# A change to a kernel

A Trainium2 kernel in raw Bass. Each change is traced through the code before it is run; then its result is given, and at the end why.

## The inputs

From the reference program:

~~~python
kernel_name = 'mk_gnn_ffn_d1_gnn_r8_111f4b'
~~~

The reference program's inputs, by name, type and shape:

~~~text
x: float32 [1250, 512]
src: int32 [20000]
dst: int32 [20000]
edge_attr_512: float32 [20000, 512]
L0_gnn_W1: float32 [512, 512]
L0_gnn_b1: float32 [512]
L0_gnn_W2: float32 [512, 512]
L0_gnn_b2: float32 [512]
L0_gnn_gamma: float32 [512]
L0_gnn_beta: float32 [512]
L0_ffn_router_w: float32 [8, 512]
L0_ffn_w_gate: float32 [8, 512, 1024]
L0_ffn_w_up: float32 [8, 512, 1024]
L0_ffn_w_down: float32 [8, 1024, 512]
~~~

## The kernel

This version passes the check below. Parts that the changes do not touch are left out, as marked.

~~~python
from contextlib import ExitStack
import concourse.bass as bass
from concourse import mybir
F32 = mybir.dt.float32
F32R = mybir.dt.float32r
F16 = mybir.dt.float16
I32 = mybir.dt.int32
ALU = mybir.AluOpType
ACT = mybir.ActivationFunctionType
AX = mybir.AxisListType
P = 128
BANK = 512
EPS = 1e-5
FAR = -3.0e38
def gnn_moe_program(nc, x, src, dst, edge_attr, W1, b1, W2, b2, gamma, beta,
                    router_w, w_gate, w_up, w_down, out):
    N, D = x.shape
    E = src.shape[0]
    NX, _, H = w_gate.shape
    NT = -(-N // P)
    LASTN = N - (NT - 1) * P
    NP = NT * P
    KD, KH = D // P, H // P
    J = 4
    STEP = P * J
    NFULL = E // STEP
    TAILP = E - NFULL * STEP
    NSTEP = NFULL + 1
    RING = 5
    ROUNDS = NSTEP // RING
    assert NSTEP % RING == 0 and 0 < TAILP <= P
    SLOTS = (2 * N + NX * P) // P
    SURE = -(-2 * N // P)
    CHUNKS = [(0, BANK), (BANK, BANK), (2 * BANK, NP - 2 * BANK)]
    NC = len(CHUNKS)
    EARLY = CHUNKS[0][1] // P
    LATER = [(EARLY + (NT - EARLY) * m // (KD - 1), EARLY + (NT - EARLY) * (m + 1) // (KD - 1))
             for m in range(KD - 1)]
    TURNED = (3, 4, 7, 2)
    NOWHERE = 2048
    GROUPS = [(0, 3), (3, 6), (6, 9), (9, NT)]
    HALF = NT // 2
    GUC, DC = KD, 2
    PIECE = 2 * H
    SRING = 3
# ... lines 46 to 48 left out
    RROWS = 8
    assert (GUC + DC) % SRING == 0 and PIECE == KH // DC * D
    xn_dram = nc.dram_tensor("xn_rows", [N, D], F32, kind="Internal").ap()
    x2_dram = nc.dram_tensor("x2_rows", [NP, D], F32, kind="Internal").ap()
    sum_dram = nc.dram_tensor("sum_rows", [NP + P, D], F32, kind="Internal").ap()
    with ExitStack() as ctx:
        def sb(name, shape, dt=F32):
            return ctx.enter_context(nc.sbuf_tensor(name, shape, dt))
        def sem(name):
            return ctx.enter_context(nc.semaphore(name))
        KB = 1024
        base = -(-nc.sbuf_base // 64) * 64
        O_XN, O_AGG, O_RAW, O_G = 20 * KB, 40 * KB, 60 * KB, 84 * KB
        ctx.enter_context(nc.sbuf_tensor("arena", [P, 188 * KB + 64], mybir.dt.uint8))
        def at(name, offset, shape, dt=F32):
            return nc.alloc_sbuf_tensor_at(name, [P, *shape], dt, offset=base + offset)
# ... lines 65 to 74 left out
        raw = at("raw", O_RAW, [SRING, PIECE])
# ... lines 76 to 83 left out
        W1_h, W2_h, W2_l = (at(n, O_G + (80 + 8 * i) * KB, [KD, D], F32R)
                            for i, n in enumerate(("W1_h", "W2_h", "W2_l")))
        W1_l = at("W1_l", O_RAW, [KD, D], F32R)
        x2T = at("x2T", O_AGG, [4, KD, P])
        hot = at("hot", O_G + 72 * KB, [2 * NT, P], F16)
        slotE = at("slotE", O_G + 77 * KB, [2 * NT, SLOTS], F16)
        slotB = at("slotB", O_AGG + 8 * KB, [2 * NT, SLOTS], F16)
        slotW = at("slotW", O_AGG + 16 * KB, [2 * NT, 3, SLOTS], F16)
        def pieces(name, *places):
            return [at(f"{name}{i}", O_G + k * KB, [PIECE], F32R) for i, k in enumerate(places)]
# ... lines 94 to 97 left out
        before = sb("before", [P, P], F16)
        ones = sb("ones", [P, P], F16)
        node = sb("node", [P, NP], F16)
# ... lines 101 to 103 left out
        valid = sb("valid", [P, NT])
# ... lines 105 to 124 left out
        L = sb("L", [P, NT, NX])
# ... lines 126 to 130 left out
        M = sb("M", [P, NT, NX], F16)
# ... lines 132 to 134 left out
        w12 = sb("w12", [P, 2, NT])
        wt = sb("wt", [P, 3, NT])
        cnt_i = sb("cnt_i", [P, 2, NX], I32)
        tiles = sb("tiles", [P, NX])
        first = sb("first", [P, NX + 1])
        last_i = sb("last_i", [1, 1], I32)
        cmp7 = sb("cmp7", [1, 2, SLOTS, NX - 1], F16)
        tile_f = sb("tile_f", [1, 3, SLOTS])
        tile_v = sb("tile_v", [1, 3, SLOTS], I32)
# ... lines 144 to 150 left out
        nobody = sb("nobody", [P, 1])
        unused = sb("unused", [P, SLOTS])
        target = sb("target", [P, SLOTS], I32)
        w_rest = sb("w_rest", [P, 2, 2 * NT])
        w_part = sb("w_part", [P, 3, 2 * NT], F16)
        w_sum = sb("w_sum", [P, SLOTS])
        w_slot = sb("w_slot", [P, SLOTS])
        ps = ctx.enter_context(nc.psum_tensor("ps", [P, 8, BANK], F32))
        def sems(names):
            return [sem(n) for n in names.split()]
        s_const, s_padx, s_padids, s_zero, s_fill = sems("s_const s_padx s_padids s_zero s_fill")
        s_xin = [sem(f"s_xin{g}") for g in range(len(GROUPS))]
        s_var, s_std, s_shift, s_xna, s_xnv, s_xnd = sems("s_var s_std s_shift s_xna s_xnv s_xnd")
        s_agg0, s_xnt, s_xntc = sems("s_agg0 s_xnt s_xntc")
        s_ids, s_idf, s_span, s_tps, s_idx, s_spanv = sems("s_ids s_idf s_span s_tps s_idx s_spanv")
        s_vec, s_w12, s_w12h, s_w12l, s_dve = sems("s_vec s_w12 s_w12h s_w12l s_dve")
        s_ea = [sem(f"s_ea{r}") for r in range(RING)]
        s_xg = [sem(f"s_xg{r}") for r in range(RING)]
        s_idxc, s_idxr, s_sum, s_msg, s_step = sems("s_idxc s_idxr s_sum s_msg s_step")
        s_hot, s_seg, s_acc, s_agg = sems("s_hot s_seg s_acc s_agg")
        s_tr, s_trh, s_trl = sems("s_tr s_trh s_trl")
        s_l1, s_u, s_uh, s_ul, s_l2, s_l2c = sems("s_l1 s_u s_uh s_ul s_l2 s_l2c")
# ... lines 173 to 176 left out
        s_d, s_ex, s_M, s_rank = sems("s_d s_ex s_M s_rank")
        s_tab, s_hotr, s_slot, s_sloti = sems("s_tab s_hotr s_slot s_sloti")
# ... lines 179 to 183 left out
        s_target, s_wparts, s_wslot = sems("s_target s_wparts s_wslot")
        block = ctx.enter_context(nc.Block())
        def xrows(ap, a, b):
            return ap[a * P:b * P, :].rearrange("(c p) d -> p c d", p=P)
        def row_tile(n):
            return nc.s_assert_within(n, 0, SLOTS, skip_runtime_bounds_check_because="at most SLOTS tiles")
        def normed(engine, g, b):
            engine.wait_ge(s_xna, g + 1)
            engine.wait_ge(s_xnv, b - (g + 1))
        @block.sync
        def _(sp):
            for g, (a, b) in enumerate(GROUPS):
                if b < NT:
                    sp.dma_start(x_sb[:, a:b, :], xrows(x, a, b)).then_inc(s_xin[g], 16)
                else:
                    sp.wait_ge(s_padx, 1)
                    sp.dma_start(x_sb[0:LASTN, NT - 1, :], x[(NT - 1) * P:N, :]).then_inc(s_xin[g], 16)
            sp.wait_ge(s_ids, 64)
            def load_edges(g, r):
                sp.dma_start(ea[:, r, :, :],
                             edge_attr[bass.ds(g * STEP, STEP), :].rearrange("(p j) d -> p j d", j=J)
                             ).then_inc(s_ea[r], 16)
            AHEAD = 2
            for r in range(RING):
                if r == AHEAD:
                    sp.wait_ge(s_xnd, 16 * len(GROUPS))
                load_edges(r, r)
            with sp.Fori(1, ROUNDS - 1) as i:
                for r in range(RING):
                    g = i * RING + r
                    sp.wait_ge(s_step, g - RING + 1)
                    load_edges(g, r)
            for r in range(RING):
                g = NSTEP - RING + r
                sp.wait_ge(s_step, g - RING + 1)
                if g < NFULL:
                    load_edges(g, r)
                else:
                    sp.dma_start(ea[0:TAILP, r, 0, :], edge_attr[g * STEP:E, :]).then_inc(s_ea[r], 16)
            def load_gu(e, k):
                for half, w in enumerate((w_gate, w_up)):
                    sp.dma_start(raw[:, k % SRING, half * H:(half + 1) * H], w[e, k * P:(k + 1) * P, :]
                                 ).then_inc(s_raw[k % SRING], 16)
            def load_dn(e, c):
                r = (GUC + c) % SRING
                kk = KH // DC
                for half in (0, 1):
                    k0 = c * kk + half * kk // 2
                    sp.dma_start(raw[:, r, half * H:(half + 1) * H].rearrange("p (k d) -> p k d", d=D),
                                 w_down[e, k0 * P:(k0 + kk // 2) * P, :].rearrange("(k p) d -> p k d", p=P)
                                 ).then_inc(s_raw[r], 16)
            sp.wait_ge(s_w12l, 2)
            load_gu(0, 1)
            sp.wait_ge(s_ul, NC * KD)
            load_gu(0, 2)
            sp.wait_ge(s_l1, NC * KD)
            load_gu(0, 0)
            def rest(e):
                sp.wait_ge(s_gul, e * GUC + 1)
                load_gu(e, 3)
                for c in range(DC):
                    sp.wait_ge(s_gul, e * GUC + (c + 2))
                    load_dn(e, c)
            rest(0)
            with sp.Fori(1, NX) as e:
                sp.wait_ge(s_gul, e * GUC)
                load_gu(e, 0)
                for k in (1, 2):
                    sp.wait_ge(s_dnl, e * DC - DC + k)
                    load_gu(e, k)
                rest(e)
            sp.wait_ge(s_all, 1)
            most = N // 16 * 16
            sp.dma_start(out[0:most, :].rearrange("(a r) d -> a (r d)", a=16),
                         sum_dram[0:most, :].rearrange("(a r) d -> a (r d)", a=16)).then_inc(s_outd, 16)
            sp.dma_start(out[most:N, :], sum_dram[most:N, :]).then_inc(s_outd, 16)
            sp.wait_ge(s_outd, 32)
        @block.gpsimd
        def _(pool):
# ... lines 263 to 275 left out
            def gathers(g, count, r, parts=P, width=J):
                pool.tensor_copy(idx[:, r, :], srcT[:, bass.ds(g, 1), :].rearrange("p a j -> p (a j)")
                                 ).then_inc(s_idxc, 1)
                pool.wait_ge(s_idxc, count)
                pool.sem_inc(s_idxr, 1)
                for j in range(width):
                    pool.indirect_dma_start(xg[0:parts, r, j, :], None, xn_dram[:, :],
                                            bass.IndirectOffsetOnAxis(ap=idx[0:parts, r, j:j + 1], axis=0)
                                            ).then_inc(s_xg[r], 16)
# ... lines 285 to 302 left out
            def rows_of(n):
                pool.indirect_dma_start(rows[:, n % RROWS, :], None, x2_dram[:, :],
                                        bass.IndirectOffsetOnAxis(ap=slot_i[:, n:n + 1], axis=0)
                                        ).then_inc(s_rows, 16)
                pool.wait_ge(s_rows, 16 * (n + 1))
                pool.sem_inc(s_rrdy, 1)
            def add_results(n):
                pool.wait_ge(s_ysb, n + 2)
                pool.wait_ge(s_added, 16 * (n + 1))
                pool.indirect_dma_start(sum_dram[:, :], bass.IndirectOffsetOnAxis(ap=target[:, n:n + 1], axis=0),
                                        y_sb[:, :], None, compute_op=ALU.add).then_inc(s_added, 16)
            for n in range(RROWS):
                rows_of(n)
            pool.dma_start(sum_dram[NP:NP + P, :], y_sb[:, :]).then_inc(s_added, 16)
            pool.wait_ge(s_sum0, 32)
            pool.wait_ge(s_target, 1)
            for n in range(SLOTS):
                if n < SURE:
# ... lines 321 to 331 left out
        def _(act):
# ... lines 333 to 340 left out
            for t, v in enumerate((b1, b2, gamma, beta)):
                act.dma_start(vecs[t * KD:(t + 1) * KD, :], v.rearrange("(k p) -> k p", p=P)).then_inc(s_vec, 16)
            act.dma_start(rw[:, :], router_w[:, :]).then_inc(s_vec, 16)
            for g, (a, b) in enumerate(GROUPS):
                act.wait_ge(s_var, g + 1)
# ... lines 346 to 348 left out
                               scale=rstd[:, a:a + 1]).then_inc(s_xna, 1)
                normed(act, g, b)
                if b < NT:
                    act.dma_start(xrows(xn_dram, a, b), xn[:, a:b, :]).then_inc(s_xnd, 16)
                else:
                    act.dma_start(xn_dram[(NT - 1) * P:N, :], xn[0:LASTN, NT - 1, :]).then_inc(s_xnd, 16)
            for i, w in enumerate((W1, W2)):
                act.dma_start(raw[:, i, :].rearrange("p (k d) -> p k d", k=KD), w.rearrange("(k p) d -> p k d", p=P)
                              ).then_inc(s_w12, 16)
            act.wait_ge(s_xnd, 16 * len(GROUPS))
            for g, (a, b) in enumerate(GROUPS):
                act.wait_ge(s_agg0, g + 1)
                for c in range(a, b):
                    act.wait_ge(s_xnt, c + 1)
                    act.copy(xnT[:, c, :, :], ps[:, 2 + c % 2, :].rearrange("p (k n) -> p k n", k=KD)
                             ).then_inc(s_xntc, 1)
            act.wait_ge(s_spanv, 1)
            act.wait_ge(s_w12, 32)
            for i, w in enumerate((W1_h, W2_h)):
                act.copy(w[:, :, :], raw[:, i, :].rearrange("p (k d) -> p k d", k=KD)).then_inc(s_w12h, 1)
            def relu(r, count, width=J):
                act.wait_ge(s_sum, count)
                act.activation(ea[:, r, 0:width, :], ea[:, r, 0:width, :], ACT.Relu).then_inc(s_msg, 1)
            with act.Fori(0, ROUNDS - 1) as i:
                for r in range(RING):
                    relu(r, i * RING + (r + 1))
            for r in range(RING):
                g = NSTEP - RING + r
                relu(r, g + 1, J if g < NFULL else 1)
            def aggregate_high(a, b):
                for c in range(a, b):
                    act.wait_ge(s_tr, c + 1)
                    act.copy(hT_h[:, :, c * P:(c + 1) * P],
                             ps[:, TURNED[c % 4], :].rearrange("p (k n) -> p k n", k=KD)).then_inc(s_trh, 1)
            aggregate_high(0, EARLY)
            for n, (lo, w) in enumerate(CHUNKS):
                for m in range(KD):
# ... lines 386 to 393 left out
                    act.wait_ge(s_u, i + 1)
                    act.copy(uT_h[:, n % 2, m, 0:w], u32[:, i % 2, 0:w]).then_inc(s_uh, 1)
            def part_gu(k, e):
                act.wait_ge(s_raw[k % SRING], 32 * (e * 2 + (k // SRING + 1)))
                act.copy(gu_h[k][:, :], raw[:, k % SRING, :]).then_inc(s_guh, 1)
            act.wait_ge(s_l1, NC * KD)
            for k in range(SRING):
# ... lines 401 to 409 left out
            def token(c):
                act.wait_ge(s_x2t, c + 1)
                act.copy(x2T[:, c % 4, :, :], ps[:, 3 + c % 4, :].rearrange("p (k n) -> p k n", k=KD)
                         ).then_inc(s_x2ca, 1)
# ... lines 414 to 430 left out
            act.wait_ge(s_d, 1)
            act.activation(wt[:, 1, :], wt[:, 0, :], ACT.Exp).then_inc(s_ex, 1)
            def part_dn(c, e):
                r = (GUC + c) % SRING
                act.wait_ge(s_raw[r], 32 * (e * 2 + 2))
                act.copy(dn_h[c][:, :], raw[:, r, :]).then_inc(s_dnh, 1)
            def silu(n):
                act.wait_ge(s_gu, n * GUC + GUC)
                act.activation(hid[:, :], ps[:, 0:2, :].rearrange("p a b -> p (a b)"), ACT.Silu).then_inc(s_sig, 1)
            def rows_high(n):
                act.wait_ge(s_rt, n + 1)
                act.copy(rT_h[:, :, :], ps[:, 7, :].rearrange("p (k n) -> p k n", k=KD)).then_inc(s_rh, 1)
            def hidden_high(n):
                for half in (0, 1):
                    act.wait_ge(s_ht, n * 2 + (half + 1))
                    act.copy(hidT_h[:, half * 4:half * 4 + 4, :],
                             ps[:, 4 + half, :].rearrange("p (k n) -> p k n", k=4)).then_inc(s_hh, 1)
# ... lines 448 to 479 left out
        def _(dve):
            chain = [0]
            def fresh(ins):
                chain[0] += 1
                ins.then_inc(s_dve, 1)
            def settled():
                dve.wait_ge(s_dve, chain[0])
            def link(ins):
                fresh(ins)
                settled()
# ... lines 490 to 499 left out
            def moments(c):
                fresh(dve.bn_stats(stats[:, c, :], x_sb[:, c, :]))
            def variances(a, b):
                settled()
                for c in range(a, b):
                    fresh(dve.bn_aggr(mv[:, c, :], stats[:, c, :]))
                settled()
                return dve.tensor_scalar(mv[:, a:b, 1], mv[:, a:b, 1], EPS, None, ALU.add)
            def shifts(a, b):
                link(dve.reciprocal(rstd[:, a:b], rstd[:, a:b]))
                return dve.scalar_tensor_tensor(out=shift[:, a:b], in0=mv[:, a:b, 0], scalar=-1.0,
                                                in1=rstd[:, a:b], op0=ALU.mult, op1=ALU.mult)
# ... lines 512 to 525 left out
            dve.tensor_reduce(span[:, 0:1], ids_f[:, 1, :], AX.X, ALU.min).then_inc(s_span, 1)
            dve.tensor_reduce(span[:, 1:2], ids_f[:, 1, :], AX.X, ALU.max).then_inc(s_span, 1)
            dve.wait_ge(s_const, 5)
            fresh(dve.tensor_copy(node[:, :], node_i[:, :]))
# ... lines 530 to 538 left out
            link(dve.tensor_copy(span_f[:, :, :], span_v[:, :, :]))
            dve.tensor_scalar(span_v[:, :, :], span_f[:, :, :], float(NT - 1), None, ALU.min).then_inc(s_spanv, 1)
            for g, (a, b) in enumerate(GROUPS):
                normed(dve, g, b)
# ... lines 543 to 551 left out
            def add(r, count, width=J):
                dve.wait_ge(s_ea[r], count * 16)
                dve.wait_ge(s_xg[r], count * 16 * J - 16 * (J - width))
                dve.tensor_tensor(ea[:, r, 0:width, :], ea[:, r, 0:width, :], xg[:, r, 0:width, :], ALU.add
                                  ).then_inc(s_sum, 1)
# ... lines 557 to 560 left out
            def accumulate(u):
                k = dve.snap(behind, min_val=0, max_val=NT - 1)
                dve.wait_ge(s_seg, u * J)
                dve.wait_ge(s_acc, u)
                a = agg[:, bass.ds(k, 1), :].rearrange("p a d -> p (a d)")
                b = ps[:, bass.ds((u + 1) % 2, 1), :].rearrange("p a d -> p (a d)")
                dve.tensor_tensor(a, a, b, ALU.add).then_inc(s_acc, 1)
            def segment(g, width=J):
                lo, hi = (dve.value_load(span_v[0:1, k, bass.ds(g, 1)], min_val=0, max_val=NT - 1) for k in (0, 1))
                with dve.Fori(lo, hi + 1) as k:
                    u = dve.snap(unit, min_val=1, max_val=NSTEP * NT)
                    for j in range(width):
                        dve.wait_ge(s_seg, u * J - (J - 1) + j)
                        dve.tensor_tensor(onehot[:, j, :], node[:, bass.ds(k * P, P)],
                                          dstT[:, bass.ds(g, 1), j].broadcast_to([P, P]), ALU.is_equal
                                          ).then_inc(s_hot, J // width)
                    accumulate(u)
                    dve.reg_mov(behind, k)
                    dve.reg_add(unit, unit, 1)
            dve.wait_ge(s_agg0, len(GROUPS))
            add(0, 1)
            add(1, 1)
            for i, (w, h) in enumerate(((W1_l, W1_h), (W2_l, W2_h))):
                dve.wait_ge(s_w12h, i + 1)
                dve.tensor_tensor(w[:, :, :], raw[:, i, :].rearrange("p (k d) -> p k d", k=KD),
                                  h[:, :, :].bitcast(F32), ALU.subtract).then_inc(s_w12l, 1)
            dve.wait_ge(s_spanv, 1)
            with dve.Fori(0, ROUNDS - 1) as i:
                for r in range(RING):
                    segment(i * RING + r)
                    add((r + 2) % RING, i + 1 + (r + 2) // RING)
            for r in range(RING):
                g = NSTEP - RING + r
                segment(g, J if g < NFULL else 1)
                if r + 2 < RING:
                    add(r + 2, ROUNDS, J if g + 2 < NFULL else 1)
            accumulate(dve.snap(unit, min_val=1, max_val=NSTEP * NT + 1))
            products = dve.snap(unit, min_val=1, max_val=NSTEP * NT + 1)
            dve.wait_ge(s_acc, products + 1)
            dve.sem_inc(s_agg, 1)
            def aggregate_low(a, b):
                for c in range(a, b):
                    dve.wait_ge(s_trh, c + 1)
                    dve.tensor_tensor(hT_l[:, :, c * P:(c + 1) * P],
                                      ps[:, TURNED[c % 4], :].rearrange("p (k n) -> p k n", k=KD),
                                      hT_h[:, :, c * P:(c + 1) * P].bitcast(F32), ALU.subtract).then_inc(s_trl, 1)
            def hidden_low(n):
                lo, w = CHUNKS[n]
                for m in range(KD):
                    i = n * KD + m
                    if n == 0 and m < KD - 1:
                        aggregate_low(*LATER[m])
                    dve.wait_ge(s_uh, i + 1)
                    dve.tensor_tensor(uT_l[:, n % 2, m, 0:w], u32[:, i % 2, 0:w],
                                      uT_h[:, n % 2, m, 0:w].bitcast(F32), ALU.subtract).then_inc(s_ul, 1)
            def second(n):
                lo, w = CHUNKS[n]
                for m in range(KD):
                    i = n * KD + m
                    dve.wait_ge(s_l2, i + 1)
                    def tiles_of(a):
                        return a.rearrange("p (c n) -> p c n", n=P)
                    dve.scalar_tensor_tensor(out=tiles_of(oT[:, m, lo:lo + w]), in0=tiles_of(ps[:, i % 2, 0:w]),
                                             scalar=vecT[:, 1, m:m + 1], in1=xnT[:, lo // P:(lo + w) // P, m, :],
                                             op0=ALU.add, op1=ALU.add).then_inc(s_l2c, 1)
                    dve.wait_ge(s_l2c, i + 1)
                    fresh(dve.bn_stats(bst[:, m, n, :], oT[:, m, lo:min(lo + w, N)]))
            aggregate_low(0, EARLY)
            hidden_low(0)
            for n in range(1, NC):
                hidden_low(n)
                second(n - 1)
            second(NC - 1)
            settled()
            for m in range(KD):
                fresh(dve.bn_aggr(bmv[:, m, :], bst[:, m, :, :].rearrange("p n s -> p (n s)")))
            settled()
            dve.tensor_scalar(bmv[:, :, 1], bmv[:, :, 1], EPS, None, ALU.add).then_inc(s_bvar, 1)
            dve.wait_ge(s_bstd, 1)
            link(dve.reciprocal(bsc[:, 0, :], bsc[:, 0, :]))
            link(dve.tensor_tensor(bsc[:, 1, :], bsc[:, 0, :], vecT[:, 2, :], ALU.mult))
            link(dve.tensor_tensor(bsc[:, 0, :], bmv[:, :, 0], bsc[:, 1, :], ALU.mult))
            dve.tensor_tensor(bsc[:, 2, :], vecT[:, 3, :], bsc[:, 0, :], ALU.subtract).then_inc(s_bsc, 1)
            dve.wait_ge(s_bsc, 1)
            for half in (0, 1):
                cols = slice(half * HALF * P, (half + 1) * HALF * P)
                for m in range(KD // 2, KD):
                    dve.tensor_scalar(oT[:, m, cols], oT[:, m, cols], bsc[:, 1, m:m + 1], bsc[:, 2, m:m + 1],
                                      ALU.mult, ALU.add).then_inc(s_bnd, 1)
            for half in (0, 1):
                a, b = half * HALF, (half + 1) * HALF
# ... lines 652 to 660 left out
            for c in X2_DVE:
                dve.tensor_scalar(xn[:, c, :], x_sb[:, c, :], rstd[:, c:c + 1], shift[:, c:c + 1],
                                  ALU.mult, ALU.add).then_inc(s_x2v, 1)
            for c in X2T_DVE:
                dve.wait_ge(s_x2t, c + 1)
                dve.tensor_copy(x2T[:, c % 4, :, :], ps[:, 3 + c % 4, :].rearrange("p (k n) -> p k n", k=KD)
                                ).then_inc(s_x2cv, 1)
            def part_gu(k, e):
                dve.wait_ge(s_guh, e * GUC + (k + 1))
                dve.tensor_tensor(gu_l[k][:, :], raw[:, k % SRING, :], gu_h[k][:, :].bitcast(F32),
                                  ALU.subtract).then_inc(s_gul, 1)
            part_gu(0, 0)
            def spread(v):
                return v.unsqueeze(2).broadcast_to([P, NT, NX])
# ... lines 675 to 677 left out
            for k, (logit, mask) in enumerate(((L, M1), (L2, M2))):
# ... lines 679 to 683 left out
                if k == 0:
                    link(dve.scalar_tensor_tensor(out=L2[:, :, :], in0=M1[:, :, :], scalar=FAR, in1=L[:, :, :],
                                                  op0=ALU.mult, op1=ALU.add))
            dve.tensor_tensor(wt[:, 0, :], v12[:, 1, :], v12[:, 0, :], ALU.subtract).then_inc(s_d, 1)
            fresh(dve.tensor_tensor(M1[:, :, :], M1[:, :, :], spread(valid[:, :]), ALU.mult))
            fresh(dve.tensor_tensor(M2[:, :, :], M2[:, :, :], spread(valid[:, :]), ALU.mult))
            settled()
            dve.tensor_tensor(M[:, :, :], M1[:, :, :], M2[:, :, :], ALU.add).then_inc(s_M, 1)
            part_gu(1, 0)
            dve.wait_ge(s_ex, 1)
            link(dve.tensor_scalar(wt[:, 2, :], wt[:, 1, :], 1.0, None, ALU.add))
            link(dve.reciprocal(w12[:, 0, :], wt[:, 2, :]))
            link(dve.tensor_tensor(w12[:, 1, :], wt[:, 1, :], w12[:, 0, :], ALU.mult))
            link(dve.tensor_tensor(w12[:, :, :], w12[:, :, :], valid[:, :].unsqueeze(1).broadcast_to([P, 2, NT]),
                                   ALU.mult))
            w_all = w12[:, :, :].rearrange("p k c -> p (k c)")
            link(dve.tensor_copy(w_part[:, 0, :], w_all))
            link(dve.tensor_tensor(w_rest[:, 0, :], w_all, w_part[:, 0, :], ALU.subtract))
            link(dve.tensor_scalar(w_part[:, 1, :], w_rest[:, 0, :], 2048.0, None, ALU.mult))
            link(dve.scalar_tensor_tensor(out=w_rest[:, 1, :], in0=w_rest[:, 0, :], scalar=2048.0,
                                          in1=w_part[:, 1, :], op0=ALU.mult, op1=ALU.subtract))
            fresh(dve.tensor_scalar(w_part[:, 2, :], w_rest[:, 1, :], 2048.0, None, ALU.mult))
            dve.wait_ge(s_rank, 1)
            link(dve.tensor_reduce(cnt[:, :], ps[:, 1, 0:NT * NX].rearrange("p (c e) -> p e c", e=NX), AX.X, ALU.add))
            link(dve.tensor_scalar(cnt_i[:, 0, :], cnt[:, :], float(P - 1), None, ALU.add))
            link(dve.tensor_scalar(cnt_i[:, 1, :], cnt_i[:, 0, :], 7, None, ALU.arith_shift_right))
            link(dve.tensor_scalar(tiles[:, :], cnt_i[:, 1, :], 1.0, None, ALU.max))
            for e in range(NX):
# ... lines 712 to 734 left out
                settled()
                dve.tensor_tensor(hot[:, part, :], node[:, 0:P].unsqueeze(1).broadcast_to([P, NT, P]),
                                  ps_f[:, 0, part].unsqueeze(2).broadcast_to([P, NT, P]), ALU.is_equal
                                  ).then_inc(s_hotr, 1)
            dve.wait_ge(s_slot, 1)
            dve.tensor_scalar(slot_i[:, 0:SLOTS], ps[:, 2, 0:SLOTS], -1.0, 0.0, ALU.add, ALU.max).then_inc(s_sloti, 1)
            for i in range(3):
                dve.tensor_tensor(slotW[:, :, i, :], slotE[:, :, :],
                                  w_part[:, i, :].unsqueeze(2).broadcast_to([P, 2 * NT, SLOTS]), ALU.mult
                                  ).then_inc(s_wparts, 1)
            link(dve.tensor_scalar(unused[:, :], ps[:, 2, 0:SLOTS], 0.0, nobody[:, :], ALU.is_equal, ALU.mult))
            dve.scalar_tensor_tensor(out=target[:, :], in0=ps[:, 2, 0:SLOTS], scalar=-1.0, in1=unused[:, :],
                                     op0=ALU.add, op1=ALU.add).then_inc(s_target, 1)
            part_gu(2, 0)
            starts = first[0:1, 1:NX].unsqueeze(1).broadcast_to([1, SLOTS, NX - 1])
            fresh(dve.tensor_tensor(cmp7[:, 0, :, :], node[0:1, 0:SLOTS].unsqueeze(2).broadcast_to([1, SLOTS, NX - 1]),
                                    starts, ALU.is_ge))
            fresh(dve.tensor_tensor(cmp7[:, 1, :, :],
                                    node[0:1, 1:SLOTS + 1].unsqueeze(2).broadcast_to([1, SLOTS, NX - 1]),
                                    starts, ALU.is_equal))
            settled()
            fresh(dve.tensor_reduce(tile_f[:, 0:2, :], cmp7[:, :, :, :], AX.X, ALU.add))
            fresh(dve.tensor_scalar(tile_f[:, 2, :], node[0:1, 0:SLOTS], first[0:1, NX:NX + 1], None, ALU.is_lt))
            settled()
            fresh(dve.tensor_copy(tile_v[:, :, :], tile_f[:, :, :]))
            fresh(dve.tensor_scalar(last_i[:, :], first[0:1, NX:NX + 1], -1.0, None, ALU.add))
            settled()
            dve.sem_inc(s_tab, 1)
            def part_dn(c, e):
                dve.wait_ge(s_dnh, e * DC + (c + 1))
                dve.tensor_tensor(dn_l[c][:, :], raw[:, (GUC + c) % SRING, :], dn_h[c][:, :].bitcast(F32),
                                  ALU.subtract).then_inc(s_dnl, 1)
            def row_copy(n):
                if not isinstance(n, int) or n:
                    dve.wait_ge(s_rt, n)
                dve.wait_ge(s_rrdy, n + 1)
                dve.tensor_scalar(row_cur[:, :], rows[:, bass.ds(n % RROWS, 1), :].rearrange("p a d -> p (a d)"),
                                  1.0, None, ALU.mult).then_inc(s_rcur, 1)
            def rows_low(n):
                dve.wait_ge(s_rh, n + 1)
                dve.tensor_tensor(rT_l[:, :, :], ps[:, 7, :].rearrange("p (k n) -> p k n", k=KD),
                                  rT_h[:, :, :].bitcast(F32), ALU.subtract).then_inc(s_rl, 1)
            def multiply(n):
                dve.wait_ge(s_sig, n + 1)
                dve.tensor_tensor(hid[:, :], hid[:, :], ps[:, 2:4, :].rearrange("p a b -> p (a b)"), ALU.mult
                                  ).then_inc(s_hid, 1)
            def hidden_low_part(n):
                for half in (0, 1):
                    dve.wait_ge(s_hh, n * 2 + (half + 1))
                    a = slice(half * 4, half * 4 + 4)
                    dve.tensor_tensor(hidT_l[:, a, :], ps[:, 4 + half, :].rearrange("p (k n) -> p k n", k=4),
                                      hidT_h[:, a, :].bitcast(F32), ALU.subtract).then_inc(s_hl, 1)
            def result(n):
                dve.wait_ge(s_added, n * 16 + 16)
                dve.wait_ge(s_y, n * DC + DC)
                dve.tensor_scalar(y_sb[:, :], ps[:, 6, :], w_slot[:, bass.ds(n, 1)], None, ALU.mult
                                  ).then_inc(s_ysb, 1)
            row_copy(0)
            rows_low(0)
            part_gu(3, 0)
            row_copy(1)
            dve.wait_ge(s_wslot, 1)
            link(dve.tensor_copy(w_slot[:, :], ps[:, 6, 2 * SLOTS:3 * SLOTS]))
            for i in (1, 0):
                link(dve.scalar_tensor_tensor(out=w_sum[:, :] if i else w_slot[:, :],
                                              in0=w_slot[:, :] if i else w_sum[:, :], scalar=1.0 / 2048,
                                              in1=ps[:, 6, i * SLOTS:(i + 1) * SLOTS], op0=ALU.mult, op1=ALU.add))
            dve.sem_inc(s_ysb, 1)
# ... lines 803 to 831 left out
        def _(pe):
            def turn(bank, c0, source, parts=P):
                cols = source.shape[-1]
                return pe.transpose(ps[0:cols, bank, c0:c0 + parts], source, ident[0:parts, 0:parts])
            def three(outs, left, right, first, last):
                lh, ll = left
                for o, (rh, rl) in zip(outs, right):
                    pe.matmul(o, lh, rh, start=first, stop=False, skip_group_check=True)
                for o, (rh, rl) in zip(outs, right):
                    pe.matmul(o, lh, rl, start=False, stop=False, skip_group_check=True)
                for o, (rh, rl) in zip(outs, right):
                    ins = pe.matmul(o, ll, rh, start=False, stop=last, skip_group_check=True)
                return ins
# ... lines 845 to 853 left out
            last.then_inc(s_tps, 1)
            pe.wait_ge(s_vec, 80)
            turn(7, 0, vecs[:, :], 4 * KD)
            for k in range(KD):
# ... lines 858 to 870 left out
            def segment(g, r, count, width=J):
                lo, hi = (pe.value_load(span_v[0:1, k, bass.ds(g, 1)], min_val=0, max_val=NT - 1) for k in (0, 1))
                with pe.Fori(lo, hi + 1) as k:
                    u = pe.snap(unit, min_val=1, max_val=NSTEP * NT)
                    pe.wait_ge(s_msg, count)
                    pe.wait_ge(s_acc, u)
                    acc = ps[:, bass.ds(u % 2, 1), :].rearrange("p a d -> p (a d)")
                    parts = P if width == J else TAILP
                    for j in range(width):
                        pe.wait_ge(s_hot, u * J - (J - 1) + j)
                        pe.matmul(acc, onehot[0:parts, j, :], ea[0:parts, r, j, :], start=(j == 0),
                                  stop=(j == width - 1)).then_inc(s_seg, J // width)
                    pe.reg_add(unit, unit, 1)
                pe.matmul(ps[:, 2, 0:1], ident[:, :], ident[:, 0:1], start=True, stop=True).then_inc(s_step, 1)
            pe.wait_ge(s_spanv, 1)
            with pe.Fori(0, ROUNDS - 1) as i:
                for r in range(RING):
# ... lines 888 to 891 left out
            def turn_aggregate(a, b):
                for c in range(a, b):
                    if c >= 4:
                        pe.wait_ge(s_trl, c - 3)
                    for k in range(KD):
                        last = turn(TURNED[c % 4], k * P, agg[:, c, k * P:(k + 1) * P])
                    last.then_inc(s_tr, 1)
            pe.wait_ge(s_agg, 1)
            turn_aggregate(0, EARLY)
            pe.wait_ge(s_w12l, 2)
            def first_layer(n):
                lo, w = CHUNKS[n]
                pe.wait_ge(s_trl, (lo + w) // P)
                for m in range(KD):
                    i = n * KD + m
                    if i >= 2:
                        pe.wait_ge(s_u, i - 1)
                    for k in range(KD):
                        cols = slice(m * P, (m + 1) * P)
                        last = three([ps[:, 5 + i % 2, 0:w]], (W1_h[:, k, cols], W1_l[:, k, cols]),
                                     [(hT_h[:, k, lo:lo + w], hT_l[:, k, lo:lo + w])], k == 0, k == KD - 1)
                    last.then_inc(s_l1, 1)
                    if n == 0 and m < KD - 1:
                        turn_aggregate(*LATER[m])
            def second_layer(n):
                lo, w = CHUNKS[n]
                pe.wait_ge(s_ul, (n + 1) * KD)
                for m in range(KD):
                    i = n * KD + m
                    if i >= 2:
                        pe.wait_ge(s_l2c, i - 1)
                    cols = slice(m * P, (m + 1) * P)
                    for k in range(KD):
                        last = three([ps[:, i % 2, 0:w]], (W2_h[:, k, cols], W2_l[:, k, cols]),
                                     [(uT_h[:, n % 2, k, 0:w], uT_l[:, n % 2, k, 0:w])], k == 0, k == KD - 1)
                    last.then_inc(s_l2, 1)
            first_layer(0)
            for n in range(1, NC):
                first_layer(n)
                second_layer(n - 1)
            second_layer(NC - 1)
            for c in range(NT):
                if c % HALF == 0:
                    pe.wait_ge(s_bna, (c // HALF + 1) * KD // 2)
                    pe.wait_ge(s_bnd, (c // HALF + 1) * KD // 2)
                if c >= 2:
# ... lines 938 to 941 left out
            def turn_token(c):
                if c in X2_DVE:
                    pe.wait_ge(s_x2v, c - X2_DVE[0] + 1)
                else:
                    pe.wait_ge(s_x2a, c + 1 if c < HALF else c + 1 - len(X2_DVE))
                for k in range(KD):
                    last = turn(3 + c % 4, k * P, xn[:, c, k * P:(k + 1) * P])
                last.then_inc(s_x2t, 1)
            LEAD = 2
# ... lines 951 to 976 left out
            def turn_rows(n):
                pe.wait_ge(s_rcur, n + 1)
                for k in range(KD):
                    last = turn(7, k * P, row_cur[:, k * P:(k + 1) * P])
                last.then_inc(s_rt, 1)
            def gate_up(n, e):
                pe.wait_ge(s_rl, n + 1)
                for k in range(KD):
                    pe.wait_ge(s_gul, e * GUC + (k + 1))
                    halves = [slice(b * BANK, (b + 1) * BANK) for b in range(PIECE // BANK)]
                    three([ps[:, b, :] for b in range(PIECE // BANK)], (rT_h[:, k, :], rT_l[:, k, :]),
                          [(gu_h[k][:, a], gu_l[k][:, a]) for a in halves], k == 0, k == KD - 1).then_inc(s_gu, 1)
            def turn_hidden(n):
                pe.wait_ge(s_hid, n + 1)
                for half in (0, 1):
                    for k in range(4):
                        a = (half * 4 + k) * P
                        last = turn(4 + half, k * P, hid[:, a:a + P])
                    last.then_inc(s_ht, 1)
            def down(n, e):
                pe.wait_ge(s_ysb, n + 1)
                kk = KH // DC
                for c in range(DC):
                    pe.wait_ge(s_dnl, e * DC + (c + 1))
                    pe.wait_ge(s_hl, n * 2 + (c + 1))
                    for i in range(kk):
                        k = c * kk + i
                        a = slice(i * D, (i + 1) * D)
                        last = three([ps[:, 6, :]], (hidT_h[:, k, :], hidT_l[:, k, :]),
                                     [(dn_h[c][:, a], dn_l[c][:, a])], k == 0, k == KH - 1)
                    last.then_inc(s_y, 1)
            def expert_of(n):
                return pe.value_load(tile_v[0:1, 0, bass.ds(n, 1)], min_val=0, max_val=NX - 1)
# ... lines 1010 to 1027 left out
_INS = ['x', 'src', 'dst', 'edge_attr_512', 'L0_gnn_W1', 'L0_gnn_b1', 'L0_gnn_W2', 'L0_gnn_b2', 'L0_gnn_gamma',
        'L0_gnn_beta', 'L0_ffn_router_w', 'L0_ffn_w_gate', 'L0_ffn_w_up', 'L0_ffn_w_down']
def kernel(**inputs):
# ... lines 1031 to 1036 left out
    for name in _INS:
        a = _np.ascontiguousarray(inputs[name])
        arrays[f"in_{name}_dram"] = a
        args.append(nc.dram_tensor(f"in_{name}_dram", a.shape, _mybir.dt.from_np(a.dtype), kind="ExternalInput").ap())
    out = nc.dram_tensor("out_0_dram", inputs["x"].shape, _mybir.dt.from_np(_np.dtype("float32")),
# ... lines 1042 to 1046 left out
~~~

## The check

Each version is built for the chip and then run in the instruction-level simulator with its race detector on. The run must end, and the outputs must be finite and agree with the reference within bounds. A version can fail by a data race, a semaphore race, a deadlock, NaN or inf, wrong values, a read of memory that it has not written, or a refusal by the build. The simulator fills memory that was never written with NaN and refuses most reads of bytes that still belong to an earlier tile.

## Change 1, to the kernel above

~~~diff
--- before.py
+++ after.py
@@ -163,7 +163,8 @@
         s_var, s_std, s_shift, s_xna, s_xnv, s_xnd = sems("s_var s_std s_shift s_xna s_xnv s_xnd")
         s_agg0, s_xnt, s_xntc = sems("s_agg0 s_xnt s_xntc")
         s_ids, s_idf, s_span, s_tps, s_idx, s_spanv = sems("s_ids s_idf s_span s_tps s_idx s_spanv")
-        s_vec, s_w12, s_w12h, s_w12l, s_dve = sems("s_vec s_w12 s_w12h s_w12l s_dve")
+        s_vec, s_w12h, s_w12l, s_dve = sems("s_vec s_w12h s_w12l s_dve")
+        s_w12 = [sem(f"s_w{i}") for i in (1, 2)]
         s_ea = [sem(f"s_ea{r}") for r in range(RING)]
         s_xg = [sem(f"s_xg{r}") for r in range(RING)]
         s_idxc, s_idxr, s_sum, s_msg, s_step = sems("s_idxc s_idxr s_sum s_msg s_step")
@@ -220,6 +221,9 @@
                     load_edges(g, r)
                 else:
                     sp.dma_start(ea[0:TAILP, r, 0, :], edge_attr[g * STEP:E, :]).then_inc(s_ea[r], 16)
+            for i, w in enumerate((W1, W2)):
+                sp.dma_start(raw[:, i, :].rearrange("p (k d) -> p k d", k=KD), w.rearrange("(k p) d -> p k d", p=P)
+                             ).then_inc(s_w12[i], 16)
             def load_gu(e, k):
                 for half, w in enumerate((w_gate, w_up)):
                     sp.dma_start(raw[:, k % SRING, half * H:(half + 1) * H], w[e, k * P:(k + 1) * P, :]
@@ -352,9 +356,6 @@
                     act.dma_start(xrows(xn_dram, a, b), xn[:, a:b, :]).then_inc(s_xnd, 16)
                 else:
                     act.dma_start(xn_dram[(NT - 1) * P:N, :], xn[0:LASTN, NT - 1, :]).then_inc(s_xnd, 16)
-            for i, w in enumerate((W1, W2)):
-                act.dma_start(raw[:, i, :].rearrange("p (k d) -> p k d", k=KD), w.rearrange("(k p) d -> p k d", p=P)
-                              ).then_inc(s_w12, 16)
             act.wait_ge(s_xnd, 16 * len(GROUPS))
             for g, (a, b) in enumerate(GROUPS):
                 act.wait_ge(s_agg0, g + 1)
@@ -362,10 +363,6 @@
                     act.wait_ge(s_xnt, c + 1)
                     act.copy(xnT[:, c, :, :], ps[:, 2 + c % 2, :].rearrange("p (k n) -> p k n", k=KD)
                              ).then_inc(s_xntc, 1)
-            act.wait_ge(s_spanv, 1)
-            act.wait_ge(s_w12, 32)
-            for i, w in enumerate((W1_h, W2_h)):
-                act.copy(w[:, :, :], raw[:, i, :].rearrange("p (k d) -> p k d", k=KD)).then_inc(s_w12h, 1)
             def relu(r, count, width=J):
                 act.wait_ge(s_sum, count)
                 act.activation(ea[:, r, 0:width, :], ea[:, r, 0:width, :], ACT.Relu).then_inc(s_msg, 1)
@@ -375,6 +372,9 @@
             for r in range(RING):
                 g = NSTEP - RING + r
                 relu(r, g + 1, J if g < NFULL else 1)
+            for i, w in enumerate((W1_h, W2_h)):
+                act.wait_ge(s_w12[i], 16)
+                act.copy(w[:, :, :], raw[:, i, :].rearrange("p (k d) -> p k d", k=KD)).then_inc(s_w12h, 1)
             def aggregate_high(a, b):
                 for c in range(a, b):
                     act.wait_ge(s_tr, c + 1)
@@ -580,17 +580,20 @@
             dve.wait_ge(s_agg0, len(GROUPS))
             add(0, 1)
             add(1, 1)
-            for i, (w, h) in enumerate(((W1_l, W1_h), (W2_l, W2_h))):
-                dve.wait_ge(s_w12h, i + 1)
-                dve.tensor_tensor(w[:, :, :], raw[:, i, :].rearrange("p (k d) -> p k d", k=KD),
-                                  h[:, :, :].bitcast(F32), ALU.subtract).then_inc(s_w12l, 1)
             dve.wait_ge(s_spanv, 1)
             with dve.Fori(0, ROUNDS - 1) as i:
                 for r in range(RING):
                     segment(i * RING + r)
                     add((r + 2) % RING, i + 1 + (r + 2) // RING)
+            def split_low(i):
+                w, h = ((W1_l, W1_h), (W2_l, W2_h))[i]
+                dve.wait_ge(s_w12h, i + 1)
+                dve.tensor_tensor(w[:, :, :], raw[:, i, :].rearrange("p (k d) -> p k d", k=KD),
+                                  h[:, :, :].bitcast(F32), ALU.subtract).then_inc(s_w12l, 1)
             for r in range(RING):
                 g = NSTEP - RING + r
+                if g == NFULL:
+                    split_low(0)
                 segment(g, J if g < NFULL else 1)
                 if r + 2 < RING:
                     add(r + 2, ROUNDS, J if g + 2 < NFULL else 1)
@@ -627,6 +630,7 @@
                     fresh(dve.bn_stats(bst[:, m, n, :], oT[:, m, lo:min(lo + w, N)]))
             aggregate_low(0, EARLY)
             hidden_low(0)
+            split_low(1)
             for n in range(1, NC):
                 hidden_low(n)
                 second(n - 1)
@@ -690,19 +694,6 @@
             settled()
             dve.tensor_tensor(M[:, :, :], M1[:, :, :], M2[:, :, :], ALU.add).then_inc(s_M, 1)
             part_gu(1, 0)
-            dve.wait_ge(s_ex, 1)
-            link(dve.tensor_scalar(wt[:, 2, :], wt[:, 1, :], 1.0, None, ALU.add))
-            link(dve.reciprocal(w12[:, 0, :], wt[:, 2, :]))
-            link(dve.tensor_tensor(w12[:, 1, :], wt[:, 1, :], w12[:, 0, :], ALU.mult))
-            link(dve.tensor_tensor(w12[:, :, :], w12[:, :, :], valid[:, :].unsqueeze(1).broadcast_to([P, 2, NT]),
-                                   ALU.mult))
-            w_all = w12[:, :, :].rearrange("p k c -> p (k c)")
-            link(dve.tensor_copy(w_part[:, 0, :], w_all))
-            link(dve.tensor_tensor(w_rest[:, 0, :], w_all, w_part[:, 0, :], ALU.subtract))
-            link(dve.tensor_scalar(w_part[:, 1, :], w_rest[:, 0, :], 2048.0, None, ALU.mult))
-            link(dve.scalar_tensor_tensor(out=w_rest[:, 1, :], in0=w_rest[:, 0, :], scalar=2048.0,
-                                          in1=w_part[:, 1, :], op0=ALU.mult, op1=ALU.subtract))
-            fresh(dve.tensor_scalar(w_part[:, 2, :], w_rest[:, 1, :], 2048.0, None, ALU.mult))
             dve.wait_ge(s_rank, 1)
             link(dve.tensor_reduce(cnt[:, :], ps[:, 1, 0:NT * NX].rearrange("p (c e) -> p e c", e=NX), AX.X, ALU.add))
             link(dve.tensor_scalar(cnt_i[:, 0, :], cnt[:, :], float(P - 1), None, ALU.add))
@@ -738,28 +729,7 @@
                                   ).then_inc(s_hotr, 1)
             dve.wait_ge(s_slot, 1)
             dve.tensor_scalar(slot_i[:, 0:SLOTS], ps[:, 2, 0:SLOTS], -1.0, 0.0, ALU.add, ALU.max).then_inc(s_sloti, 1)
-            for i in range(3):
-                dve.tensor_tensor(slotW[:, :, i, :], slotE[:, :, :],
-                                  w_part[:, i, :].unsqueeze(2).broadcast_to([P, 2 * NT, SLOTS]), ALU.mult
-                                  ).then_inc(s_wparts, 1)
-            link(dve.tensor_scalar(unused[:, :], ps[:, 2, 0:SLOTS], 0.0, nobody[:, :], ALU.is_equal, ALU.mult))
-            dve.scalar_tensor_tensor(out=target[:, :], in0=ps[:, 2, 0:SLOTS], scalar=-1.0, in1=unused[:, :],
-                                     op0=ALU.add, op1=ALU.add).then_inc(s_target, 1)
             part_gu(2, 0)
-            starts = first[0:1, 1:NX].unsqueeze(1).broadcast_to([1, SLOTS, NX - 1])
-            fresh(dve.tensor_tensor(cmp7[:, 0, :, :], node[0:1, 0:SLOTS].unsqueeze(2).broadcast_to([1, SLOTS, NX - 1]),
-                                    starts, ALU.is_ge))
-            fresh(dve.tensor_tensor(cmp7[:, 1, :, :],
-                                    node[0:1, 1:SLOTS + 1].unsqueeze(2).broadcast_to([1, SLOTS, NX - 1]),
-                                    starts, ALU.is_equal))
-            settled()
-            fresh(dve.tensor_reduce(tile_f[:, 0:2, :], cmp7[:, :, :, :], AX.X, ALU.add))
-            fresh(dve.tensor_scalar(tile_f[:, 2, :], node[0:1, 0:SLOTS], first[0:1, NX:NX + 1], None, ALU.is_lt))
-            settled()
-            fresh(dve.tensor_copy(tile_v[:, :, :], tile_f[:, :, :]))
-            fresh(dve.tensor_scalar(last_i[:, :], first[0:1, NX:NX + 1], -1.0, None, ALU.add))
-            settled()
-            dve.sem_inc(s_tab, 1)
             def part_dn(c, e):
                 dve.wait_ge(s_dnh, e * DC + (c + 1))
                 dve.tensor_tensor(dn_l[c][:, :], raw[:, (GUC + c) % SRING, :], dn_h[c][:, :].bitcast(F32),
@@ -790,9 +760,43 @@
                 dve.tensor_scalar(y_sb[:, :], ps[:, 6, :], w_slot[:, bass.ds(n, 1)], None, ALU.mult
                                   ).then_inc(s_ysb, 1)
             row_copy(0)
+            dve.wait_ge(s_ex, 1)
+            link(dve.tensor_scalar(wt[:, 2, :], wt[:, 1, :], 1.0, None, ALU.add))
+            link(dve.reciprocal(w12[:, 0, :], wt[:, 2, :]))
+            link(dve.tensor_tensor(w12[:, 1, :], wt[:, 1, :], w12[:, 0, :], ALU.mult))
+            link(dve.tensor_tensor(w12[:, :, :], w12[:, :, :], valid[:, :].unsqueeze(1).broadcast_to([P, 2, NT]),
+                                   ALU.mult))
+            w_all = w12[:, :, :].rearrange("p k c -> p (k c)")
+            link(dve.tensor_copy(w_part[:, 0, :], w_all))
+            link(dve.tensor_tensor(w_rest[:, 0, :], w_all, w_part[:, 0, :], ALU.subtract))
+            link(dve.tensor_scalar(w_part[:, 1, :], w_rest[:, 0, :], 2048.0, None, ALU.mult))
+            link(dve.scalar_tensor_tensor(out=w_rest[:, 1, :], in0=w_rest[:, 0, :], scalar=2048.0,
+                                          in1=w_part[:, 1, :], op0=ALU.mult, op1=ALU.subtract))
+            fresh(dve.tensor_scalar(w_part[:, 2, :], w_rest[:, 1, :], 2048.0, None, ALU.mult))
             rows_low(0)
             part_gu(3, 0)
             row_copy(1)
+            for i in range(3):
+                dve.tensor_tensor(slotW[:, :, i, :], slotE[:, :, :],
+                                  w_part[:, i, :].unsqueeze(2).broadcast_to([P, 2 * NT, SLOTS]), ALU.mult
+                                  ).then_inc(s_wparts, 1)
+            link(dve.tensor_scalar(unused[:, :], ps[:, 2, 0:SLOTS], 0.0, nobody[:, :], ALU.is_equal, ALU.mult))
+            dve.scalar_tensor_tensor(out=target[:, :], in0=ps[:, 2, 0:SLOTS], scalar=-1.0, in1=unused[:, :],
+                                     op0=ALU.add, op1=ALU.add).then_inc(s_target, 1)
+            starts = first[0:1, 1:NX].unsqueeze(1).broadcast_to([1, SLOTS, NX - 1])
+            fresh(dve.tensor_tensor(cmp7[:, 0, :, :], node[0:1, 0:SLOTS].unsqueeze(2).broadcast_to([1, SLOTS, NX - 1]),
+                                    starts, ALU.is_ge))
+            fresh(dve.tensor_tensor(cmp7[:, 1, :, :],
+                                    node[0:1, 1:SLOTS + 1].unsqueeze(2).broadcast_to([1, SLOTS, NX - 1]),
+                                    starts, ALU.is_equal))
+            settled()
+            fresh(dve.tensor_reduce(tile_f[:, 0:2, :], cmp7[:, :, :, :], AX.X, ALU.add))
+            fresh(dve.tensor_scalar(tile_f[:, 2, :], node[0:1, 0:SLOTS], first[0:1, NX:NX + 1], None, ALU.is_lt))
+            settled()
+            fresh(dve.tensor_copy(tile_v[:, :, :], tile_f[:, :, :]))
+            fresh(dve.tensor_scalar(last_i[:, :], first[0:1, NX:NX + 1], -1.0, None, ALU.add))
+            settled()
+            dve.sem_inc(s_tab, 1)
             dve.wait_ge(s_wslot, 1)
             link(dve.tensor_copy(w_slot[:, :], ps[:, 6, 2 * SLOTS:3 * SLOTS]))
             for i in (1, 0):
@@ -898,7 +902,7 @@
                     last.then_inc(s_tr, 1)
             pe.wait_ge(s_agg, 1)
             turn_aggregate(0, EARLY)
-            pe.wait_ge(s_w12l, 2)
+            pe.wait_ge(s_w12l, 1)
             def first_layer(n):
                 lo, w = CHUNKS[n]
                 pe.wait_ge(s_trl, (lo + w) // P)
@@ -928,6 +932,8 @@
             first_layer(0)
             for n in range(1, NC):
                 first_layer(n)
+                if n == 1:
+                    pe.wait_ge(s_w12l, 2)
                 second_layer(n - 1)
             second_layer(NC - 1)
             for c in range(NT):
~~~

### Trace

1. The hunks, in the diff's order.
 - Semaphores: `s_w12` becomes a list of two.
 - SP: the W1 and W2 loads into `raw[:, 0]` and `raw[:, 1]` now follow the last edge load.
 - ACT: those loads go, and the `W1_h`/`W2_h` copies move behind the last `relu`. The waits `s_spanv` 1 and `s_w12` 32 go; `s_w12[i]` 16 comes in.
 - DVE: the `W1_l` subtraction moves before the last `segment`, and the `W2_l` one after `hidden_low(0)`.
 - DVE: the `wt`/`w12`/`w_part`/`w_rest` chain moves from after `part_gu(1, 0)` to between `row_copy(0)` and `rows_low(0)`.
 - DVE: `slotW`, `unused`, `target` (PSUM bank 2) and the `cmp7`/`tile_f`/`tile_v`/`last_i`/`s_tab` group move behind `row_copy(1)`.
 - PE: the wait before the first layer drops to `s_w12l` 1, and a wait for 2 comes before `second_layer(0)`.

2. W loads on SP. `xn` at 20 KB and `agg` at 40 KB are each 20 KB, so a row of D = 512 floats gives NT = 10, KD = 4. H is two banks, 1024, so PIECE = 2048 floats, 8 KB, and `raw` spans 60 to 84 KB in three slots. W1 fills slot 0 and W2 slot 1. Can a load overwrite live bytes? The next writers of the slots are `load_gu(0, 1)` behind `s_w12l` 2 and `load_gu(0, 0)` behind `s_l1` NC*KD. Both slots were already held from early on in the older order, so the later load shortens the tenancy at its front. Each semaphore now has one DMA and a wait for the full 16. The DMA page says only the full count means that the data has landed, so this is sound.

3. ACT's dropped `s_spanv` wait. Could the `W1_h` copy at `O_G + 80 KB` now come before the early DVE work? The last `relu` waits for `s_sum` NSTEP. Adds 3 and later sit behind DVE's own `dve.wait_ge(s_spanv, 1)`, so the order holds transitively.

4. Does `split_low(0)` close a cycle? NFULL = NSTEP - 1, so it runs at r = 4. It waits for `s_w12h` 1, which ACT gives after `relu(4, NSTEP)`. That needs the last `add`, which DVE issues at r = 2 (`r + 2 < RING`), before the split. SP's last edge load waits for `s_step` >= NSTEP - 5, which older PE segments give, and the W loads follow it. DVE has nothing outstanding that any of these needs. No cycle here.

5. `W1_l` lies at `O_RAW`, over `raw[:, 0]`: the subtraction is elementwise in place, with equal offsets. PE's `s_w12l` 1 covers `W1_l`, and through DVE's `s_w12h` wait also `W1_h`. For W2: `hidden_low(0)` needs `s_uh` up to 4, which needs only `first_layer(0)`. Then `split_low(1)` brings `s_w12l` to 2. PE waits for 2 after `first_layer(1)`. Both increments come from DVE in order. The SP wait for 2 before `load_gu(0, 1)` still covers the last read of slot 1.

6. The weight chain. New DVE order: `row_copy(0)`, wait `s_ex`, links for `wt`, `w12`, `w_part[:, 0]`, `w_rest[:, 0]`, `w_part[:, 1]`, `w_rest[:, 1]`, then
 `fresh(dve.tensor_scalar(w_part[:, 2, :], w_rest[:, 1, :], 2048.0, None, ALU.mult))`
 and `rows_low(0)`, `part_gu(3, 0)`, `row_copy(1)`, and the `slotW` loop. Each `link` waits on `s_dve` until the running count, so each of its readers is ordered. The last write uses `fresh`, which increments `s_dve` and does not wait.

7. Who waits for that last write before `slotW` reads `w_part[:, 2]` at i = 2? In the older order the next lines were `dve.wait_ge(s_rank, 1)` and `link(dve.tensor_reduce(cnt...))`, whose `settled()` covered the running count, the `w_part[:, 2]` increment included. That `link` stayed behind when the chain moved.

8. Take the count just before the last `fresh` as c. After it `chain[0]` is c + 1, and the last wait seen was for c. Then:
 - `rows_low(0)` waits for `s_rh` 1, from ACT after `s_rt` 1, from PE after `s_rcur` 1, from `row_copy(0)`: older than the write.
 - `part_gu(3, 0)` waits for `s_guh` 4, which ACT gives after a load whose SP wait is `s_gul` 1: older than the write.
 - `row_copy(1)` waits for `s_rt` 1, again from `row_copy(0)`, and for `s_rrdy` 2, from gathers through `slot_i`: not caused by the write.
 - The three `slotW` instructions carry no wait; the first `settled()` is inside `link(... unused ...)`, after all three.
 So nothing waits for `s_dve` c + 1 before the i = 2 read.

9. Does DVE program order suffice? The VectorE page says that the drain does not make a same-engine read-after-write safe and that a semaphore is the ordering. It adds that one intervening DVE op removed the stale read on silicon, and several ops stand between here, so the chip may give the right numbers. That observation is not a synchronising edge. The code itself waits on its own engine's increments, as in `dve.wait_ge(s_l2c, i + 1)` before `bn_stats`. A detector of unordered accesses sees a write of `w_part[:, 2, :]` and a read of the same SBUF bytes with no wait between.

10. The other reads in the moved blocks. `w_part[:, 0]` and `[:, 1]` are linked. `target` reads `unused` after a `link`. `cmp7`, `tile_f` and `tile_v` keep their `settled()`. `first` was written well before.

11. Bank 2. `unused` and `target` read `ps[:, 2, 0:SLOTS]` after `rows_low(0)` has given `s_rl` 1. `gate_up(0, ...)` writes banks 0 to 3, and its printed waits, `s_rl` and `s_gul` 1, can be met before those reads. Whether PE first waits for `s_wparts` or `s_tab` is in lines left out (951-976 and 1010-1027). The same lines decide whether PE waits for `s_wparts` or `s_tab` ahead of `turn_rows(0)`. That would be a cycle, since `rows_low(0)` needs `s_rt` 1 and both of those signals now follow it. Neither point is settled by printed lines.

12. Weighing: the W move is ordered throughout. The moved weight chain has lost the `settled()` behind its last `fresh`, and the printed lines from that write to its read in the `slotW` loop are contiguous and hold no substitute. This is the firm finding. A cycle on PE and a bank 2 overlap are only possible. The forecast is a data race on `w_part[:, 2, :]` between two DVE instructions.

Verdict before the run: it fails with a data race (chance of passing: 13 in 100).

### Result

The version failed with a data race.

~~~text
RaceCondition: Single-core race (core 0)
READ(w_part) without proper synchronization with prior op WRITE(w_part) which is DVE instruction #508, but this READ is only synchronized with DVE instructions through #507.
Prior Instruction I-2785 : DVE TensorScalarPtr wait:S[s_dve]>=127 out=[dt.float16@w_part_set+40:[[60, 128], [1, 20]]] in=[dt.float32@w_rest_set+20:[[40, 128], [1, 20]], 2048] op0=AluOpType.mult reverse0=False op1=AluOpType.bypass reverse1=False apply_transpose=False is_tensor_scalar_addr=False is_scalar_tensor_tensor=False is_tensor_tensor_scan=False negate_second_output=False  update:S[s_dve]++1
Current Instruction I-2795 : DVE TensorTensor out=[dt.float16@slotW_79_set+54:[[1620, 128], [81, 20], [1, 27]]] in=[dt.float16@slotE_77_set:[[540, 128], [1, 540]], dt.float16@w_part_set+40:[[60, 128], [1, 20], [0, 27]]] op=AluOpType.mult  update:S[s_wparts]++1
~~~

## Trying a fix

Steps 7 and 8 found this fault. The prior write, DVE #508 (I-2785), is the `fresh` on `w_part[:, 2, :]`, offset 40; its own wait, `s_dve` 127, covers only #507. I-2795 is `slotW` at i = 2. A `settled()` before that loop supplies the count 128 while letting `rows_low(0)` start first.

~~~diff
--- before.py
+++ after.py
@@ -777,4 +777,5 @@
             part_gu(3, 0)
             row_copy(1)
+            settled()
             for i in range(3):
                 dve.tensor_tensor(slotW[:, :, i, :], slotE[:, :, :],
~~~

The added wait covers the `fresh` on `w_part[:, 2, :]` before any `slotW` read. Its increment comes from an older DVE instruction that depends on nothing later, so the wait adds no cycle, and no count changes. The remaining risk is bank 2: `unused` and `target` now read it after `rows_low(0)`, and left-out PE lines decide whether `gate_up` may write it first. That keeps the forecast well short of certain. Chance of passing: 62 in 100.

The patched version failed with a data race.

~~~text
PsumBankConflict: PSUM bank conflict (core 0): DVE READ(ps) and the earlier PE WRITE(ps) both use PSUM bank 2, partitions 0-31, and nothing orders them: the earlier instruction is PE instruction #790 and engine DVE is only synchronized with PE instructions through #771. Two engines may not access one 2048-byte PSUM bank within the same 32-partition quadrant at the same time, reads included and whether or not their bytes overlap (here partitions 0-127 on PE and 0-127 on DVE): the bank is one single-ported RAM per partition and the hardware does not arbitrate. On trn2 the NEFF runs to completion and NRT reports TRAINIUM_NC_ERROR_TYPE_PSUM_COLLISION (NRT_EXEC_COMPLETED_WITH_ERR, code 1004), a colliding read can return corrupted data and a colliding Activation or DVE write is mostly dropped; measured for every pairing of a PE write, an Activation read or write and a DVE read or write in one block, clean across quadrants and across banks. Order the two with a semaphore wait, or put them on different banks. (neuron-cc's scheduler fences such pairs, in a pass concourse does not run; Tile se
~~~

### A second try, on top of the first

The first fault is gone and another that it hid now shows, the bank 2 risk of step 11. DVE reads `ps` bank 2; PE instruction #790 wrote it; DVE is synchronized with PE only through #771. The message is cut and names neither instruction's text. Likely #771 ends `turn_rows(0)`. `gate_up(0, ...)` then issues 12 matmuls per k over banks 0 to 3, so number 19 is k = 1, second group, bank 2. It needs `s_rl` 1 and `s_gul` 2, both given before `unused` and `target` read bank 2. Moving those reads behind `rows_low(0)` set this off. A repair must finish both reads before `s_rl` 1. Their old place behind `s_sloti` does so: neither uses `w_part`, and only these two lines return.

~~~diff
--- before.py
+++ after.py
@@ -730,4 +730,7 @@
             dve.wait_ge(s_slot, 1)
             dve.tensor_scalar(slot_i[:, 0:SLOTS], ps[:, 2, 0:SLOTS], -1.0, 0.0, ALU.add, ALU.max).then_inc(s_sloti, 1)
+            link(dve.tensor_scalar(unused[:, :], ps[:, 2, 0:SLOTS], 0.0, nobody[:, :], ALU.is_equal, ALU.mult))
+            dve.scalar_tensor_tensor(out=target[:, :], in0=ps[:, 2, 0:SLOTS], scalar=-1.0, in1=unused[:, :],
+                                     op0=ALU.add, op1=ALU.add).then_inc(s_target, 1)
             part_gu(2, 0)
             def part_dn(c, e):
@@ -782,7 +785,4 @@
                                   w_part[:, i, :].unsqueeze(2).broadcast_to([P, 2 * NT, SLOTS]), ALU.mult
                                   ).then_inc(s_wparts, 1)
-            link(dve.tensor_scalar(unused[:, :], ps[:, 2, 0:SLOTS], 0.0, nobody[:, :], ALU.is_equal, ALU.mult))
-            dve.scalar_tensor_tensor(out=target[:, :], in0=ps[:, 2, 0:SLOTS], scalar=-1.0, in1=unused[:, :],
-                                     op0=ALU.add, op1=ALU.add).then_inc(s_target, 1)
             starts = first[0:1, 1:NX].unsqueeze(1).broadcast_to([1, SLOTS, NX - 1])
             fresh(dve.tensor_tensor(cmp7[:, 0, :, :], node[0:1, 0:SLOTS].unsqueeze(2).broadcast_to([1, SLOTS, NX - 1]),
~~~

Both bank 2 reads now precede `rows_low(0)` on DVE, so its `s_rl` increment orders them before `gate_up`. The `link` on `unused` waits only for older DVE work, and `settled()` still guards `w_part`. `s_target` comes earlier, which its reader allows. What remains is a third hidden fault: left-out PE lines place the waits for `s_wparts` and `s_tab`, and the space under `slotW` or `slotE` may be reused. Chance of passing: 77 in 100.

The patched version passed the check.

The run confirms that both orders pass together; the patched version was not run on a chip. It cures both faults, and gives up only the later place of `unused` and `target`. "A repair must finish both reads before `s_rl` 1" is too strong: a PE wait for `s_target` 1 before `gate_up(0, ...)` would also order them. What #771 is, and the count from it, was guessed at left-out lines; the move was not tested without `settled()`.

## Why change 1 failed

Two rules decide the case. A read on the same engine needs an explicit drain or a wait that covers the write, for its own increment or for one ordered after it: a later wait for an earlier count does not cover it. In the passing kernel, `link(dve.tensor_reduce(cnt[:, :], ...))` after the chain waited for the whole running count before `slotW`.

Two engines may not use one PSUM bank in the same 32-partition quadrant unless something orders them. The Trainium skill's PSUM page gives this rule. In the passing kernel the bank 2 reads stood before `rows_low(0)` in DVE's in-order queue, so `s_rl` 1 released PE's first `gate_up` only after them.

On a chip the two differ. The VectorE page measured that one intervening DVE op removes the stale read, and five stand here, so likely only the checker objects to `w_part`; that is an observation, not a guarantee. The bank 2 overlap is a hazard that trn2 reports as a collision and that can corrupt the read. No chip run is shown.

The trace in hindsight. The forecast was right, by the reported cause. Steps 7 and 8 decided it: the lost `settled()`, and no wait for c + 1 before the i = 2 read; the message gives c = 127. Step 11's bank 2 doubt was a real second fault, hidden behind the first; step 12 ranked it as only possible. Its cycle doubt is settled the other way: the patched version still gives `s_wparts` and `s_tab` after `rows_low(0)`, and passes. Step 11, step 10's claim on `first` and step 8's account of ACT's `s_guh` rested partly on left-out lines.

To carry over. When a chain ending in a `fresh` write is moved on DVE, find which later `settled()` had covered that write, and check that it, or another wait that covers the write, still stands between the write and its first reader. When PSUM reads are moved, check that they still come before the signal that lets PE write that bank, or that PE waits for them in another way.
